# A change to a kernel

A Trainium2 kernel in raw Bass. Each change is traced through the code before it is run; then its result is given, and at the end why.

## The inputs

The reference program's inputs, by name, type and shape:

~~~text
x: float32 [4, 1024, 256]
ctx_1024: float32 [4, 77, 256]
L0_xattn_W: float32 [256, 256]
L0_xattn_b: float32 [256]
L0_ffn_w_router: float32 [256, 8]
L0_ffn_w1: float32 [8, 256, 1024]
L0_ffn_b1: float32 [8, 1024]
L0_ffn_w2: float32 [8, 1024, 256]
L0_ffn_b2: float32 [8, 256]
L1_xattn_Wk: float32 [256, 256]
L1_xattn_Wv: float32 [256, 256]
L1_xattn_bv: float32 [256]
L1_xattn_Wq: float32 [256, 256]
L1_xattn_bq: float32 [256]
L1_xattn_Wo: float32 [256, 256]
L1_xattn_bo: float32 [256]
L1_ffn_w_gate: float32 [1024, 256]
L1_ffn_w_up: float32 [1024, 256]
L1_ffn_w_down: float32 [256, 1024]
~~~

## The kernel

This version passes the check below. Parts that the changes do not touch are left out, as marked.

~~~python
from contextlib import ExitStack
import concourse.bass as bass
from concourse import mybir
ALU = mybir.AluOpType
ACT = mybir.ActivationFunctionType
AX = mybir.AxisListType
F32 = mybir.dt.float32
F16 = mybir.dt.float16
BF16 = mybir.dt.bfloat16
I32 = mybir.dt.int32
U32 = mybir.dt.uint32
P = 128
B, S, D = 4, 1024, 256
M = 77
E, TOP, H = 8, 2, 1024
KD, KH = D // P, H // P
TOK = B * S
ST, TJ = 2, 4
TILES = TOK // P
BLK = 256
NBLK = TOK * TOP // BLK + E - 1
REGION = TOK + BLK
NROW = 3 * KD + E * KH
LN_EPS = 1e-5
Q_EPS = 1e-5
STAGES = 4
MAGIC = 1.5 * 2.0 ** 23
class Order:
    def __init__(self, eng, sem):
        self.eng, self.sem, self.n = eng, sem, 0
    def did(self, instruction):
        self.n += 1
        instruction.then_inc(self.sem, 1)
    def sync(self):
        if self.n:
            self.eng.wait_ge(self.sem, self.n)
    def clear(self):
        self.sync()
        self.eng.sem_clear(self.sem)
        self.n = 0
def build(nc, x, ctx_in, w0, b0, wr, w1, b1, w2, b2, wk, wv, bv, wq, bq, wo, bo, wg, wu, wd, out):
# ... lines 42 to 44 left out
    sent = nc.dram_tensor("sent", (E * REGION, 2 * D), F16, kind="Internal").ap()
    made = nc.dram_tensor("made", (NBLK * BLK, D), F32, kind="Internal").ap()
    with ExitStack() as keep:
        def sb(name, shape, dt, stack=keep):
            return stack.enter_context(nc.sbuf_tensor(name, shape, dt))
        def sem(name):
            return keep.enter_context(nc.semaphore(name))
        def pair(name):
            return [sem(f"{name}{s}") for s in range(ST)]
        def pair_sb(name, shape, dt, stack):
            return [sb(f"{name}{s}", shape, dt, stack) for s in range(ST)]
        ps = keep.enter_context(nc.psum_tensor("ps", [P, 8, 512], F32))
        ident = sb("ident", [P, P], F32)
        ident16 = sb("ident16", [P, P], F16)
        identb = sb("identb", [P, P], BF16)
        ones = sb("ones", [P, P], F32)
        onesb = sb("onesb", [P, P], BF16)
        before = sb("before", [P, P], BF16)
# ... lines 63 to 65 left out
        ctx_sb = sb("ctx_sb", [M, B, D], F32)
        g0 = sb("g0", [P, KD, B * M], F32)
        c0 = sb("c0", [1, B * M], F32)
        g1 = sb("g1", [P, KD, B * M], F32)
        c1 = sb("c1", [1, B * M], F32)
        vo = sb("vo", [M, B, D], F32)
        bcols = sb("bcols", [P, NROW], F32)
        expert = sb("expert", [P, TILES * TOP], F32)
        weight = sb("weight", [P, TILES * TOP], F32)
        rank = sb("rank", [P, TILES * TOP], F32)
        y_slot = sb("y_slot", [P, TILES * TOP], U32)
        prior = sb("prior", [P, TJ + 1, E], BF16)
# ... lines 78 to 83 stand in the diff
        w2h = sb("w2h", [P, E * KH, D], F16, s12)
        w2l = sb("w2l", [P, E * KH, D], F16, s12)
        s0 = ExitStack()
# ... lines 87 to 97 left out
        ctxT = sb("ctxT", [P, KD, B * M], F32, s0)
        eoT = sb("eoT", [P, KD, B * M], F32, s0)
        kpT = sb("kpT", [P, KD, B * M], F32, s0)
        vpT = sb("vpT", [P, KD, B * M], F32, s0)
# ... lines 102 to 109 left out
        stage = [sb(f"stage{n}", [P, 1024], F32, s1) for n in range(STAGES)]
# ... lines 111 to 119 left out
        ex2 = pair_sb("ex2", [P, TJ * TOP], F32, s1)
        hot = pair_sb("hot", [P, TJ * TOP, E], F32, s1)
        picks = pair_sb("picks", [P, TJ, E], BF16, s1)
        pri = pair_sb("pri", [P, TJ, E], BF16, s1)
        prod = pair_sb("prod", [P, TJ * TOP, E], F32, s1)
        rk2 = pair_sb("rk2", [P, TJ * TOP], F32, s1)
# ... lines 126 to 143 stand in the diff
        bxT = sb("bxT", [P, 2 * KD, BLK], F16, s2)
        hid = sb("hid", [P, KH, BLK], F32, s2)
        hidh = sb("hidh", [P, KH, BLK], F16, s2)
        hidl = sb("hidl", [P, KH, BLK], F16, s2)
        by = sb("by", [P, 2, D], F32, s2)
        b2_sb = sb("b2_sb", [P, E, D], F32, s2)
        s2.close()
        s12.close()
        s3 = ExitStack()
        gy = sb("gy", [P, TJ * TOP, D], F32, s3)
# ... lines 154 to 167 stand in the diff
        pr3 = pair_sb("pr3", [P, TJ, M], F32, s3)
        prT3 = pair_sb("prT3", [M, TJ * P], F32, s3)
        stat3 = pair_sb("stat3", [P, TJ, 6], F32, s3)
        mv3 = pair_sb("mv3", [P, TJ, 2], F32, s3)
        nt3 = pair_sb("nt3", [P, 5, TJ], F32, s3)
        nmax3 = pair_sb("nmax3", [P, TJ], F32, s3)
        esum3 = pair_sb("esum3", [P, TJ], F32, s3)
        rinv3 = pair_sb("rinv3", [P, TJ], F32, s3)
        xmax = pair_sb("xmax", [P, TJ], F32, s3)
        xscale = pair_sb("xscale", [P, TJ], F32, s3)
        hfac = pair_sb("hfac", [P, 2, TJ], F32, s3)
        xq = pair_sb("xq", [P, TJ, D], BF16, s3)
        xqT = pair_sb("xqT", [P, KD, TJ * P], BF16, s3)
        relu = [sb(f"relu{n}", [P, H], F32, s3) for n in range(2)]
        hh = pair_sb("hh", [P, H], F32, s3)
        hr = pair_sb("hr", [P, H], F32, s3)
        hq = pair_sb("hq", [P, H], BF16, s3)
        hqT = pair_sb("hqT", [P, KH, P], BF16, s3)
        hm = pair_sb("hm", [P, 5, TJ], F32, s3)
        xo = pair_sb("xo", [P, TJ, D], F32, s3)
        s3.close()
        consts_made, pool_order, vec_order = sem("consts_made"), sem("pool_order"), sem("vec_order")
        ctx_in_sem, weights_in = sem("ctx_loaded"), sem("weights_loaded")
        setup_mm, setup_out, act_order = sem("setup_mm"), sem("setup_out"), sem("act_order")
        stage_full, high_done, low_done = (
            [sem(f"{name}{n}") for n in range(STAGES)] for name in ("stage_full", "high_done", "low_done"))
        x_in, ln1, xT1_mm, xT1, score_mm, score_max, probs = (
            pair(n) for n in ("x_in", "ln1", "xT1_mm", "xT1", "score_mm", "score_max", "probs"))
        probsT_mm, probsT, attn_mm, x1_made, x1_out, ln2 = (
            pair(n) for n in ("probsT_mm", "probsT", "attn_mm", "x1_made", "x1_out", "ln2"))
        xT2_mm, xT2, logit_mm, logit_max, gates, picked, rank_mm, placed, rows_sent = (
            pair(n) for n in ("xT2_mm", "xT2", "logit_mm", "logit_max", "gates", "picked", "rank_mm",
                              "placed", "rows_sent"))
        rows_free, ln1_rstd, ln2_rstd = pair("rows_free"), pair("ln1_rstd"), pair("ln2_rstd")
        zeros_made, count_mm, tables, pads_sent = sem("zeros_made"), sem("count_mm"), sem("tables"), sem("pads_sent")
        y_placed = sem("y_placed")
# ... lines 204 to 210 stand in the diff
        x1_in, x2_made, ln3_guess, ln3_rstd, ln3, xT3_mm, xT3_made, score3_mm, score3_max, probs3 = (
            pair(n) for n in ("x1_in", "x2_made", "ln3_guess", "ln3_rstd", "ln3", "xT3_mm", "xT3_made",
                              "score3_mm", "score3_max", "probs3"))
# ... lines 214 to 216 left out
        gate_mm, up_mm, relu_made, relu2_made, h_made, h_scale, h_round, hq_made, hqT_mm, hqT_made, down_mm = (
            sem(n) for n in ("gate_mm", "up_mm", "relu_made", "relu2_made", "h_made", "h_scale", "h_round", "hq_made",
                             "hqT_mm", "hqT_made", "down_mm"))
        xo_made, out_done = sem("xo_made"), pair("out_done")
        SMALL = 16 * 11
        SENT = 16 * TJ * TOP * B
        def bank_wide(s):
            return ps[:, 4 * s:4 * s + 2, :]
        def bank_c(s):
            return ps[:, 4 * s + 2, :]
        def bank_d(s):
            return ps[:, 4 * s + 3, :]
        def by_tile(ap, width):
            return ap.rearrange("p (j m) -> p j m", j=TJ)[:, :, 0:width]
        gate_ps = ps[:, 0:2, :].rearrange("p a n -> p (a n)")
        up_ps = ps[:, 2:4, :].rearrange("p a n -> p (a n)")
        turned_ps = ps[:, 4, :].bitcast(BF16)
        down_ps = ps[:, 5, 0:D]
        attn_ps = ps[:, 6:8, :]
        def phase1(unit, loop, start=None):
            if start:
                start()
            with loop(0, B - 1) as b:
                unit((b, 0), (b, 1), (b + 1, 0))
                unit((b, 1), (b + 1, 0), (b + 1, 1))
            unit((B - 1, 0), (B - 1, 1), None)
            unit((B - 1, 1), None, None)
        def phase3(unit, loop, start=None):
            if start:
                start()
            def nth(u, b=0):
                return (b + u // ST, u % ST) if not isinstance(b, int) or 0 <= b * ST + u < B * ST else None
# ... lines 249 to 251 left out
            with loop(0, B - 2) as b:
                unit_at(1, b)
                unit_at(2, b)
            for u in range(B * ST - 3, B * ST):
                unit_at(u)
        def tile_no(b, s, j):
            return b * (ST * TJ) + (s * TJ + j)
        def token_rows(rows_ap, b, s):
            return rows_ap[bass.ds(b * S + s * TJ * P, TJ * P), :].rearrange("(j p) d -> p j d", p=P)
        def block_rows(rows_ap, row):
            return rows_ap[bass.ds(row, BLK), :].rearrange("(h p) c -> p h c", p=P)
# ... lines 263 to 266 left out
                return bass.ds(e * KD + half, 1)
            return bass.ds(e * KH + half * (KH // 2), KH // 2)
        def staged(n, which):
# ... lines 270 to 275 stand in the diff
                sp.sem_inc(x1_out[s], 16)
            for n in range(STAGES):
                sp.sem_inc(low_done[n], 1)
# ... lines 279 to 281 left out
            for n, src in enumerate((b0, bq, bv)):
# ... lines 283 to 288 left out
            def load_x(b, s):
                sp.wait_ge(x1_out[s], 16 * b + 16)
                sp.dma_start(xa[s][:], token_rows(x_rows, b, s)).then_inc(x_in[s], 16)
            def load_piece(b, n):
                e_off, which, half = stage_piece(n)
                sp.wait_ge(low_done[n % STAGES], b * (8 // STAGES) + n // STAGES + 1)
# ... lines 295 to 298 left out
                sp.dma_start(staged(n, which), src).then_inc(stage_full[n % STAGES], 16)
            def sp_unit(routing, attention, first):
                b, s = routing
# ... lines 302 to 304 left out
                sp.dma_start(token_rows(x1_rows, b, s), xa[s][:]).then_inc(x1_out[s], 16)
# ... lines 306 to 308 left out
                load_piece(b, 4 * s + 2)
                load_piece(b, 4 * s + 3)
            def sp_start():
# ... lines 312 to 324 stand in the diff
                row = sp.value_load(block_row[0:1, bass.ds(n, 1)], min_val=0, max_val=E * REGION - BLK)
                sp.dma_start(bx[:], block_rows(sent, row)).then_inc(bx_in, 16)
            load_block(0)
            sp.dma_start(b2_sb[:].rearrange("p e n -> p (e n)"),
                         b2.rearrange("(a e) n -> a (e n)", a=1).to_broadcast([P, E * D])).then_inc(b2_in, 16)
            with sp.Fori(0, NBLK) as n:
                sp.wait_ge(bxT_mm, n + 1)
# ... lines 332 to 351 stand in the diff
            def x1_of(b, s):
                sp.dma_start(xe[s][:], token_rows(x1_rows, b, s)).then_inc(x1_in[s], 16)
            def sp_start():
# ... lines 355 to 363 left out
            outputs(B - 1, ST - 1)
            for s in range(ST):
                sp.wait_ge(out_done[s], 16 * B + 16)
        @block.gpsimd
        def _(pool):
            g = nc.gpsimd
            o = Order(pool, pool_order)
            g.memset(ident[:], 0.0)
            g.memset(before[:], 1.0)
            g.memset(ones[:], 1.0)
            g.memset(onesb[:], 1.0)
            g.memset(magic[:], MAGIC)
            g.memset(prior[:], 0.0)
            o.did(g.iota(iota8[:], [[1, E]], base=0, channel_multiplier=0, allow_small_or_imprecise_dtypes=True))
            o.sync()
            g.affine_select(out=ident[:], in_=ident[:], compare_op=ALU.not_equal, fill=1.0,
                            base=0, pattern=[[-1, P]], channel_multiplier=1)
            o.did(g.affine_select(out=before[:], in_=before[:], compare_op=ALU.is_gt, fill=0.0,
                                  base=0, pattern=[[1, P]], channel_multiplier=-1))
            o.sync()
            g.tensor_copy(ident16[:], ident[:])
# ... lines 385 to 390 stand in the diff
            def low_half(b, n):
                e_off, which, half = stage_piece(n)
                at = weight_at(which, half, b * 2 + e_off)
                hi, lo = ((w1h, w1l), (w2h, w2l))[which]
                pool.wait_ge(high_done[n % STAGES], b * (8 // STAGES) + n // STAGES + 1)
                g.tensor_tensor(lo[:, at, :], staged(n, which), hi[:, at, :], ALU.subtract)\
                 .then_inc(low_done[n % STAGES], 1)
            def send(s, ns):
                for n in ns:
                    g.indirect_dma_start(sent, bass.IndirectOffsetOnAxis(x_slot[s][:, n:n + 1], 0),
                                         rows[s][:, n // TOP, :], None).then_inc(rows_sent[s], 16)
            def pool_unit1(routing, attention, first):
                b, s = routing
# ... lines 404 to 406 left out
                pool.reg_add(turn[s], turn[s], 1)
                send(s, range(0, TJ * TOP // 2))
                low_half(b, 4 * s + 2)
                low_half(b, 4 * s + 3)
                send(s, range(TJ * TOP // 2, TJ * TOP))
# ... lines 412 to 425 stand in the diff
                pool.reg_add(counts[key], counts[key], step)
            for key, step in [("y_in", 16 * TJ * TOP), ("round", 1)] + \
                    [(f"{n}{s}", 16 if n == "x1" else 1) for n in ("x1", "g3", "g4") for s in range(ST)]:
                counts[key] = pool.alloc_register(f"next_{key}")
                pool.reg_mov(counts[key], step)
            def step(instruction):
                o.did(instruction)
                o.sync()
            def newton(b, s, guess, key, done):
                awaited(guess, 1, f"{key}{s}", b, b + 1)
                y, minus_half, t, off = (nt3[s][:, n, :] for n in (1, 2, 3, 4))
                for _ in range(3):
                    step(g.tensor_tensor(t, y, y, ALU.mult))
                    step(g.tensor_tensor(t, t, minus_half, ALU.mult))
                    step(g.tensor_scalar(t, t, 1.5, None, ALU.add))
                    step(g.tensor_tensor(y, y, t, ALU.mult))
                step(g.tensor_tensor(t, y, mv3[s][:, :, 0], ALU.mult))
                g.tensor_scalar(off, t, -1.0, None, ALU.mult).then_inc(done, 1)
            def places(b, s):
                at = bass.ds(b * (ST * TJ * TOP) + s * TJ * TOP, TJ * TOP)
                g.tensor_copy(y_wt[:], weight[:, at])
                step(g.tensor_copy(y_idx[:], y_slot[:, at]))
            def gather(ns):
                for n in ns:
                    g.indirect_dma_start(gy[:, n, :], None, made,
                                         bass.IndirectOffsetOnAxis(y_idx[:, n:n + 1], 0)).then_inc(y_in, 16)
            def weighted(b, s):
                awaited(y_in, 16 * TJ * TOP, "y_in", b, b * ST + s + 1)
                weights = y_wt[:].rearrange("p (n o) -> p n o", o=1).broadcast_to([P, TJ * TOP, D])
                step(g.tensor_tensor(gy[:], gy[:], weights, ALU.mult))
            def summed(b, s):
                both = gy[:].rearrange("p (j k) n -> p j k n", k=TOP)
                step(g.tensor_tensor(both[:, :, 0, :], both[:, :, 0, :], both[:, :, 1, :], ALU.add))
                awaited(x1_in[s], 16, f"x1{s}", b, b + 1)
                g.tensor_tensor(xe[s][:], xe[s][:], both[:, :, 0, :], ALU.add).then_inc(x2_made[s], 1)
# ... lines 461 to 466 stand in the diff
            def pool_unit(b, s, before_, second, first, prep):
                if prep:
                    places(*prep)
                    gather(range(0, TJ * TOP // 2))
                if first:
                    newton(*first, ln3_guess[s], "g3", ln3_rstd[s])
                if prep:
                    gather(range(TJ * TOP // 2, TJ * TOP))
# ... lines 475 to 479 left out
                if first or second:
                    o.clear()
            def pool_start():
                prepared(0, 0)
                newton(0, 0, ln3_guess[0], "g3", ln3_rstd[0])
                o.clear()
# ... lines 486 to 488 left out
                o.clear()
                prepared(1, 0)
                o.clear()
            phase3(pool_unit, pool.Fori, pool_start)
        @block.scalar
        def _(act):
            a = nc.scalar
            BM = B * M
# ... lines 497 to 499 left out
            def two_pieces(bank):
                return ps[:, bank, :].rearrange("p (k n) -> p k n", k=KD)
            act.wait_ge(weights_in, SMALL)
            out_of(1, ctxT[:], ps[:, 0:2, 0:BM])
# ... lines 504 to 521 left out
            a.activation(c0[:], ps[0:1, 6, 0:BM], ACT.Copy).then_inc(setup_out, 1)
            act.wait_ge(setup_mm, 11)
            a.activation(g1[:], ps[:, 2:4, 0:BM], ACT.Copy, scale=scale)
            a.activation(c1[:], ps[0:1, 7, 0:BM], ACT.Copy, scale=scale).then_inc(setup_out, 1)
            for h in range(2):
                out_of(12 + h, vo[:, 2 * h:2 * h + 2, :], ps[0:M, 4 + h, :].rearrange("p (b n) -> p b n", b=2))
            def high_half(b, n):
                e_off, which, half = stage_piece(n)
                at = weight_at(which, half, b * 2 + e_off)
                act.wait_ge(stage_full[n % STAGES], 16 * (b * (8 // STAGES) + n // STAGES) + 16)
                a.activation((w1h, w2h)[which][:, at, :], staged(n, which), ACT.Copy).then_inc(high_done[n % STAGES], 1)
# ... lines 533 to 564 left out
            def act_unit1(routing, attention, first):
                b, s = routing
# ... lines 567 to 581 left out
            def act_start1():
                norm1(0, 0)
                xT1_out(0, 0)
                exps1(0, 0)
# ... lines 586 to 591 stand in the diff
                act.wait_ge(rows_sent[s], SENT)
            with act.Fori(0, NBLK) as n:
                e = act.value_load(block_expert[0:1, bass.ds(n, 1)], min_val=0, max_val=E - 1)
                for c in range(KH):
                    act.wait_ge(hid_mm, KH * n + c + 1)
                    bias = bcols[:, bass.ds(e * KH + (3 * KD + c), 1)]
# ... lines 598 to 609 stand in the diff
            def xT3_out(b, s):
                act.wait_ge(xT3_mm[s], b + 1)
                a.activation(xT3[s][:], attn_ps, ACT.Copy).then_inc(xT3_made[s], 1)
# ... lines 613 to 670 left out
        def _(dve):
# ... lines 672 to 677 left out
            def row_factors(src, stat_, mv_, nt_, done):
# ... lines 679 to 701 left out
                v.scalar_tensor_tensor(off, mv_[:, :, 0], -1.0, y, ALU.mult, ALU.mult).then_inc(done, 1)
            def neg_max(dst, src, done):
                v.tensor_reduce(dst[:], src, AX.X, ALU.max, negate=True).then_inc(done, 1)
            dve.wait_ge(consts_made, 1)
# ... lines 706 to 734 left out
            def picked_experts(b, s):
                dve.wait_ge(gates[s], b + 1)
                o.did(v.reciprocal(rinv[s][:], esum[s][:]))
                o.sync()
                o.did(v.tensor_tensor(pe_[s][:], pe_[s][:], rinv[s][:].unsqueeze(2).to_broadcast([P, TJ, E]),
                                      ALU.mult))
                o.sync()
                for j in range(TJ):
                    last = v.max(top[s][:, j, :], pe_[s][:, j, :])
                o.did(last)
                o.sync()
                for j in range(TJ):
                    last = v.max_index(topi[s][:, j, :], top[s][:, j, :], pe_[s][:, j, :])
                o.did(last)
                o.sync()
                at = bass.ds((b * ST + s) * TJ * TOP, TJ * TOP)
                v.tensor_copy(weight[:, at].rearrange("p (j k) -> p j k", k=TOP), top[s][:, :, 0:TOP])
                o.did(v.tensor_copy(ex2[s][:].rearrange("p (j k) -> p j k", k=TOP), topi[s][:, :, 0:TOP]))
                o.sync()
                v.tensor_copy(expert[:, at], ex2[s][:])
                o.did(v.tensor_tensor(hot[s][:], iota8[:].unsqueeze(1).to_broadcast([P, TJ * TOP, E]),
                                      ex2[s][:].unsqueeze(2).to_broadcast([P, TJ * TOP, E]), ALU.is_equal))
                o.sync()
                pairs = hot[s][:].rearrange("p (j k) e -> p j k e", k=TOP)
                o.did(v.tensor_tensor(picks[s][:], pairs[:, :, 0, :], pairs[:, :, 1, :], ALU.add))
                for j in range(TJ):
                    o.sync()
                    o.did(v.tensor_tensor(prior[:, j + 1, :], prior[:, j, :], picks[s][:, j, :], ALU.add))
                o.sync()
                o.did(v.tensor_copy(pri[s][:], prior[:, 0:TJ, :]))
                o.sync()
                v.tensor_copy(prior[:, 0, :], prior[:, TJ, :]).then_inc(picked[s], 1)
            def places(b, s):
                dve.wait_ge(rank_mm[s], b + 1)
                ranks = bank_c(s)[:, 64:64 + TJ * E].rearrange("p (j e) -> p j e", j=TJ)
                o.did(v.tensor_tensor(prod[s][:].rearrange("p (j k) e -> p j k e", k=TOP),
                                      hot[s][:].rearrange("p (j k) e -> p j k e", k=TOP),
                                      ranks.unsqueeze(2).to_broadcast([P, TJ, TOP, E]), ALU.mult))
                o.sync()
                o.did(v.tensor_reduce(rk2[s][:], prod[s][:], AX.X, ALU.add))
                o.sync()
                at = bass.ds((b * ST + s) * TJ * TOP, TJ * TOP)
                o.did(v.tensor_copy(rank[:, at], rk2[s][:]))
                v.scalar_tensor_tensor(x_slot[s][:], ex2[s][:], float(REGION), rk2[s][:], ALU.mult, ALU.add)\
                 .then_inc(placed[s], 1)
            def dve_unit1(routing, attention, first):
                second_norm(*routing)
                sent_rows(*routing)
                if attention:
                    max1(*attention)
# ... lines 785 to 793 stand in the diff
                first_norm(0, 0)
                first_norm(0, 1)
                max1(0, 0)
                x1(0, 0)
                o.clear()
            phase1(dve_unit1, dve.Fori, dve_start1)
            def step(instruction):
# ... lines 801 to 808 stand in the diff
            step(v.memset(cum[:], 0.0))
            for e in range(E):
                step(v.tensor_tensor(cum[:, e + 1:e + 2], cum[:, e:e + 1], nb[:, e:e + 1], ALU.add))
            step(v.tensor_scalar(bexp[:, 0:1], cum[0:1, E:E + 1], 1.0, None, ALU.subtract))
            step(v.tensor_scalar(bnum[:], bnum[:], bexp[:, 0:1], None, ALU.min))
            NB1 = NBLK + 1
            step(v.tensor_tensor(bcmp[:], cum[0:1, 1:E + 1].unsqueeze(1).to_broadcast([1, NB1, E]),
                                 bnum[:].unsqueeze(2).to_broadcast([1, NB1, E]), ALU.is_le))
            v.tensor_reduce(bexp[:], bcmp[:], AX.X, ALU.add)
            step(v.tensor_tensor(bcnt[:], bcmp[:], nb[0:1, :].unsqueeze(1).to_broadcast([1, NB1, E]), ALU.mult))
            step(v.tensor_reduce(bcum[:], bcnt[:], AX.X, ALU.add))
# ... lines 820 to 826 stand in the diff
            step(v.tensor_tensor(yhot[:], iota8[:].unsqueeze(1).to_broadcast([P, NP_, E]),
                                 expert[:].unsqueeze(2).to_broadcast([P, NP_, E]), ALU.is_equal))
            step(v.tensor_tensor(yhot[:], yhot[:], cum[:, 0:E].unsqueeze(1).to_broadcast([P, NP_, E]), ALU.mult))
# ... lines 830 to 835 stand in the diff
                 .then_inc(bxT_made, 1)
            transposed_block(0)
            dve.wait_ge(b2_in, 16)
            o.clear()
            with dve.Fori(0, NBLK) as n:
                e = dve.value_load(block_expert[0:1, bass.ds(n, 1)], min_val=0, max_val=E - 1)
                for c in range(0, KH, 2):
                    dve.wait_ge(hid_made, KH * n + c + 2)
                    o.did(v.tensor_copy(hidh[:, c:c + 2, :], hid[:, c:c + 2, :]))
                    o.sync()
                    v.tensor_tensor(hidl[:, c:c + 2, :], hid[:, c:c + 2, :], hidh[:, c:c + 2, :], ALU.subtract)\
# ... lines 847 to 849 left out
                for h in range(2):
                    dve.wait_ge(by_mm, 2 * n + h + 1)
                    v.tensor_tensor(by[:, h, :], ps[:, 4 + h, 0:D],
                                    b2_sb[:, bass.ds(e, 1), :].rearrange("p a n -> p (a n)"), ALU.add)\
# ... lines 854 to 867 stand in the diff
                    if n < 2:
                        last = v.tensor_copy((wgT, wuT)[n][:, k, :], src)
                    else:
# ... lines 871 to 876 stand in the diff
                step(last)
                for j in range(TJ):
                    last = v.bn_aggr(mv3[s][:, j, :], stat3[s][:, j, :])
                step(last)
                ve, y, minus_half, t = (nt3[s][:, n, :] for n in range(4))
                step(v.tensor_scalar(ve, mv3[s][:, :, 1], LN_EPS, None, ALU.add))
                v.tensor_scalar(minus_half, ve, -0.5, None, ALU.mult)
                step(v.tensor_scalar(t.bitcast(I32), ve.bitcast(I32), 1, None, ALU.logical_shift_right))
                v.tensor_scalar(y.bitcast(I32), t.bitcast(I32), -1.0, float(0x5F3759DF), ALU.mult, ALU.add)\
                 .then_inc(done[s], 1)
            def ln3_stats(b, s):
                dve.wait_ge(x2_made[s], b + 1)
                stats(xe[s], s, ln3_guess)
# ... lines 890 to 892 left out
            def x3(b, s):
                dve.wait_ge(probs3[s], b + 1)
                o.did(v.reciprocal(rinv3[s][:], esum3[s][:]))
# ... lines 896 to 898 left out
                for j in range(TJ):
                    last = v.scalar_tensor_tensor(xc[s][:, j, :], out4[:, j, :], rinv3[s][:, j:j + 1],
                                                  xe[s][:, j, :], ALU.mult, ALU.add)
# ... lines 902 to 905 left out
            def row_scales(b, s):
                dve.wait_ge(ln4[s], b + 1)
                step(v.tensor_reduce(xmax[s][:], xn3[s][:], AX.X, ALU.max, apply_absolute_value=True))
                step(v.tensor_scalar(xmax[s][:], xmax[s][:], Q_EPS, None, ALU.max))
                step(v.reciprocal(xscale[s][:], xmax[s][:]))
                step(v.tensor_scalar(xscale[s][:], xscale[s][:], 127.0, None, ALU.mult))
                for j in range(TJ):
                    last = v.tensor_scalar(xn3[s][:, j, :], xn3[s][:, j, :], xscale[s][:, j:j + 1], MAGIC,
                                           ALU.mult, ALU.add)
                o.did(last)
            def row_integers(b, s):
                o.sync()
                v.tensor_scalar(xq[s][:], xn3[s][:], MAGIC, None, ALU.subtract).then_inc(xq_made[s], 1)
# ... lines 919 to 922 left out
            def x4(b, s, j):
                dve.wait_ge(down_mm, tile_no(b, s, j) + 1)
                v.scalar_tensor_tensor(xo[s][:, j, :], down_ps, hm[s][:, 4, j:j + 1], xc[s][:, j, :],
                                       ALU.mult, ALU.add).then_inc(xo_made, 1)
            def dve_unit(b, s, before_, second, first, prep):
                for j in range(TJ):
# ... lines 929 to 936 left out
                    v.tensor_tensor(hh[j % 2][:], relu[j % 2][:], up_ps, ALU.mult).then_inc(h_made, 1)
# ... lines 938 to 940 left out
                    step(v.tensor_scalar(lim, top_, hfac[s][:, 0, j:j + 1], Q_EPS, ALU.mult, ALU.max))
                    step(v.reciprocal(inv, lim))
                    v.tensor_scalar(fac, inv, 127.0, hfac[s][:, 0, j:j + 1], ALU.mult, ALU.mult).then_inc(h_scale, 1)
                    o.did(v.tensor_scalar(back, lim, 1.0 / 127.0, wmean[:, 2:3], ALU.mult, ALU.mult))
# ... lines 945 to 955 left out
                    v.tensor_scalar(hq[j % 2][:], hr[j % 2][:], MAGIC, None, ALU.subtract).then_inc(hq_made, 1)
                    if j == 1 and second:
                        ln4_stats(*second)
                    if j == 2 and second:
                        row_scales(*second)
# ... lines 961 to 966 stand in the diff
                ln4_stats(0, 0)
                ln3_stats(0, 1)
                row_scales(0, 0)
                row_integers(0, 0)
                max3(0, 1)
                o.clear()
            phase3(dve_unit, dve.Fori, dve_start)
            x4(B - 1, ST - 1, TJ - 1)
        @block.tensor
        def _(pe):
            BM = B * M
            for s in range(ST):
                pe.sem_inc(placed[s], 1)
            pe.sem_inc(by_made, 1)
            def mm(out_, lhsT, rhs, first, last):
                return nc.tensor.matmul(out_, lhsT, rhs, start=first, stop=last)
            def tr(out_, in_, identity):
                return nc.tensor.matmul(out_, in_, identity, start=True, stop=True, is_transpose=True)
            pe.wait_ge(consts_made, 1)
            pe.wait_ge(ctx_in_sem, 16)
            for k in range(KD):
                for b in range(B):
                    last = tr(ps[:, k, b * M:(b + 1) * M], ctx_sb[:, b, k * P:(k + 1) * P], ident[0:M, 0:M])
            last.then_inc(setup_mm, 1)
            pe.wait_ge(weights_in, SMALL)
            tr(ps[:, 6, 0:NROW], bcols_in[:], ident[0:NROW, 0:NROW]).then_inc(setup_mm, 1)
            for n, w in enumerate((w0_sb, wk_sb, wv_sb, wo_sb)):
                for k in range(KD):
                    for c in range(KD):
                        last = tr(ps[:, 2 + n, k * D + c * P:k * D + (c + 1) * P], w[:, c, k * P:(k + 1) * P], ident[:])
                last.then_inc(setup_mm, 1)
            def product(bank, w, rhs):
                for m in range(KD):
                    for k in range(KD):
                        last = mm(ps[:, bank + m, 0:BM], w[:, k, m * P:(m + 1) * P], rhs[:, k, :], k == 0, k == KD - 1)
# ... lines 1002 to 1027 left out
            def scores(bank, b, xT_, g_, c_):
                at = bass.ds(b * M, M)
# ... lines 1030 to 1060 left out
            def logits(b, s):
                pe.wait_ge(xT2[s], b + 1)
                for j in range(TJ):
                    for k in range(KD):
                        last = mm(bank_c(s)[:, j * E:(j + 1) * E], xT[s][:, k, j * P:(j + 1) * P], wr_sb[:, k, :],
                                  k == 0, k == KD - 1)
                last.then_inc(logit_mm[s], 1)
            def ranks(b, s):
                pe.wait_ge(picked[s], b + 1)
                dst = bank_c(s)[:, 64:64 + TJ * E]
                mm(dst, before[:], picks[s][:].rearrange("p j e -> p (j e)"), True, False)
                mm(dst, onesb[:], pri[s][:].rearrange("p j e -> p (j e)"), False, True).then_inc(rank_mm[s], 1)
            def pe_unit1(routing, attention, first):
# ... lines 1074 to 1076 left out
                turn2(*routing)
                if attention:
                    turn_probs1(*attention)
                logits(*routing)
                if attention:
                    attend1(*attention)
                ranks(*routing)
            def pe_start1():
                turn1(0, 0)
                scores1(0, 0)
                turn_probs1(0, 0)
                attend1(0, 0)
            phase1(pe_unit1, pe.Fori, pe_start1)
# ... lines 1090 to 1095 stand in the diff
            def transpose_block(n):
                pe.wait_ge(bx_in, 16 * n + 16)
                bank = ps[:, 6, :].bitcast(F16).rearrange("p (c n) -> p c n", c=2 * KD)
                for h in range(2):
                    for c in range(2 * KD):
                        last = tr(bank[:, c, h * P:(h + 1) * P], bx[:, h, c * P:(c + 1) * P], ident16[:])
                last.then_inc(bxT_mm, 1)
            transpose_block(0)
            with pe.Fori(0, NBLK) as n:
                e = pe.value_load(block_expert[0:1, bass.ds(n, 1)], min_val=0, max_val=E - 1)
                pe.wait_ge(bxT_made, n + 1)
                for c in range(KH):
                    if c >= 4:
                        pe.wait_ge(hid_made, KH * n + c - 3)
                    dst = ps[:, c % 4, 0:BLK]
                    cols = slice(c * P, (c + 1) * P)
                    for k in range(KD):
                        hi = w1h[:, bass.ds(e * KD + k, 1), cols].rearrange("p a n -> p (a n)")
                        lo = w1l[:, bass.ds(e * KD + k, 1), cols].rearrange("p a n -> p (a n)")
                        mm(dst, hi, bxT[:, k, :], k == 0, False)
                        mm(dst, hi, bxT[:, KD + k, :], False, False)
                        last = mm(dst, lo, bxT[:, k, :], False, k == KD - 1)
                    last.then_inc(hid_mm, 1)
                transpose_block(n + 1)
                pe.wait_ge(by_made, 2 * n + 1)
                for h in range(2):
                    dst = ps[:, 4 + h, 0:D]
                    rows_ = slice(h * P, (h + 1) * P)
                    for c in range(KH):
                        if h == 0 and c % 2 == 0:
                            pe.wait_ge(hid_split, KH // 2 * n + c // 2 + 1)
                        hi = w2h[:, bass.ds(e * KH + c, 1), :].rearrange("p a n -> p (a n)")
                        lo = w2l[:, bass.ds(e * KH + c, 1), :].rearrange("p a n -> p (a n)")
                        mm(dst, hidh[:, c, rows_], hi, c == 0, False)
# ... lines 1130 to 1150 stand in the diff
                pe.wait_ge(ln3[s], b + 1)
                transposed_tiles(s, xn3[s], ident[:], attn_ps).then_inc(xT3_mm[s], 1)
            def scores3(b, s):
# ... lines 1154 to 1161 left out
            def turn_integers(b, s):
                pe.wait_ge(xq_made[s], b + 1)
                transposed_tiles(s, xq[s], identb[:], turned_ps.rearrange("p (k n) -> p k n", k=KD))\
                    .then_inc(xqT_mm[s], 1)
            def turn_hidden(t, j):
                pe.wait_ge(hq_made, t + 1)
                for c in range(KH):
                    last = tr(turned_ps[:, c * P:(c + 1) * P], hq[j % 2][:, c * P:(c + 1) * P], identb[:])
                last.then_inc(hqT_mm, 1)
            def down(t, j):
# ... lines 1172 to 1174 left out
                for c in range(KH):
                    last = mm(down_ps, hqT[j % 2][:, c, :], wdT[:, c, :], c == 0, c == KH - 1)
                last.then_inc(down_mm, 1)
            def widened(dst, w, s, j):
                for half in range(2):
                    n = slice(half * 512, half * 512 + 512)
                    for k in range(KD):
                        last = mm(dst[:, n], xqT[s][:, k, j * P:(j + 1) * P], w[:, k, n], k == 0, k == KD - 1)
# ... lines 1183 to 1247 left out
~~~

## The check

Each version is built for the chip and then run in the instruction-level simulator with its race detector on. The run must end, and the outputs must be finite and agree with the reference within bounds. A version can fail by a data race, a semaphore race, a deadlock, NaN or inf, wrong values, a read of memory that it has not written, or a refusal by the build. The simulator fills memory that was never written with NaN and refuses most reads of bytes that still belong to an earlier tile.

## Change 1, to the kernel above

~~~diff
--- before.py
+++ after.py
@@ -78,6 +78,11 @@
         block_expert = sb("block_expert", [1, NBLK + 1], I32)
         block_row = sb("block_row", [1, NBLK + 1], I32)
         pad_row = sb("pad_row", [1, E], I32)
+        bnum = sb("bnum", [1, NBLK + 1], F32)
+        prow = sb("prow", [1, E], F32)
+        tsum = sb("tsum", [P, 3], F32)
+        tscale = sb("tscale", [P, 3], F32)
+        wmean = sb("wmean", [P, 3], F32)
         s12 = ExitStack()
         w1h = sb("w1h", [P, E * KD, H], F16, s12)
         w1l = sb("w1l", [P, E * KD, H], F16, s12)
@@ -126,18 +131,20 @@
         x_slot = pair_sb("x_slot", [P, TJ * TOP], U32, s1)
         zrow = sb("zrow", [P, 2, 2 * D], F16, s1)
         s1.close()
+        tern = [sb(f"tern{n}", [P, H // P * D], F32, s12) for n in range(3)]
+        ternq = [sb("ternq", [P, H // P * D], BF16, s12)[:]]
+        ternq += [tern[0][:].bitcast(BF16)[:, n * H // P * D:(n + 1) * H // P * D] for n in range(2)]
         st = ExitStack()
+        sb("still_sent", [P, 12 * 1024], mybir.dt.uint8, st)
         cnt = sb("cnt", [P, E], F32, st)
         nb = sb("nb", [P, E], F32, st)
         cum = sb("cum", [P, E + 1], F32, st)
         yhot = sb("yhot", [P, TILES * TOP, E], F32, st)
         ybase = sb("ybase", [P, TILES * TOP], F32, st)
-        bnum = sb("bnum", [1, NBLK + 1], F32, st)
         bcmp = sb("bcmp", [1, NBLK + 1, E], F32, st)
         bcnt = sb("bcnt", [1, NBLK + 1, E], F32, st)
         bexp = sb("bexp", [1, NBLK + 1], F32, st)
         bcum = sb("bcum", [1, NBLK + 1], F32, st)
-        prow = sb("prow", [1, E], F32, st)
         st.close()
         s2 = ExitStack()
         bx = sb("bx", [P, 2, 2 * D], F16, s2)
@@ -154,14 +161,9 @@
         y_idx = sb("y_idx", [P, TJ * TOP], U32, s3)
         y_wt = sb("y_wt", [P, TJ * TOP], F32, s3)
         xe = pair_sb("xe", [P, TJ, D], F32, s3)
-        tern = [sb(f"tern{n}", [P, H // P * D], F32, s3) for n in range(2)]
-        ternq = [sb(f"ternq{n}", [P, H // P * D], BF16, s3) for n in range(2)]
         wgT = sb("wgT", [P, KD, H], BF16, s3)
         wuT = sb("wuT", [P, KD, H], BF16, s3)
         wdT = sb("wdT", [P, KH, D], BF16, s3)
-        tsum = sb("tsum", [P, 3], F32, s3)
-        tscale = sb("tscale", [P, 3], F32, s3)
-        wmean = sb("wmean", [P, 3], F32, s3)
         xc = pair_sb("xc", [P, TJ, D], F32, s3)
         xn3 = pair_sb("xn3", [P, TJ, D], F32, s3)
         xT3 = pair_sb("xT3", [P, KD, TJ * P], F32, s3)
@@ -204,7 +206,8 @@
         bx_in, bxT_mm, bxT_made = sem("bx_in"), sem("bxT_mm"), sem("bxT_made")
         hid_mm, hid_made, hid_split = sem("hid_mm"), sem("hid_made"), sem("hid_split")
         b2_in, by_mm, by_made, by_out = sem("b2_in"), sem("by_mm"), sem("by_made"), sem("by_out")
-        tern_in = [sem(f"tern_in{n}") for n in range(2)]
+        tern_in = [sem(f"tern_in{n}") for n in range(3)]
+        pads_placed, tern_scaled = sem("pads_placed"), sem("tern_scaled")
         tern_sum, tern_total, tern_quant, tern_T, tern_out = (
             sem(n) for n in ("tern_sum", "tern_total", "tern_quant", "tern_T", "tern_out"))
         y_in, pool_order3 = sem("y_in"), sem("pool_order3")
@@ -270,6 +273,12 @@
             k = 1 if which == 0 else KH // 2
             return stage[n % STAGES][:].rearrange("p (k c) -> p k c", k=k)
         block = keep.enter_context(nc.Block())
+        def pads(eng, experts):
+            eng.wait_ge(zeros_made, 1)
+            eng.wait_ge(pads_placed, 1)
+            for e in experts:
+                row = eng.value_load(pad_row[0:1, e:e + 1], min_val=0, max_val=E * REGION - BLK)
+                eng.dma_start(block_rows(sent, row), zrow[:]).then_inc(pads_sent, 16)
         @block.sync
         def _(sp):
             for s in range(ST):
@@ -312,13 +321,18 @@
                 for s in range(ST):
                     load_x(0, s)
             phase1(sp_unit, sp.Fori, sp_start)
-            sp.wait_ge(zeros_made, 1)
-            sp.wait_ge(tables, 1)
-            for e in range(E):
-                row = sp.value_load(pad_row[0:1, e:e + 1], min_val=0, max_val=E * REGION - BLK)
-                sp.dma_start(block_rows(sent, row), zrow[:]).then_inc(pads_sent, 16)
+            for s in range(ST):
+                sp.wait_ge(x1_out[s], 16 * B + 16)
+                sp.wait_ge(picked[s], B)
+            for n, w in enumerate((wg, wu, wd)):
+                c = H // P if n < 2 else KD
+                sp.dma_start(tern[n][:].rearrange("p (c n) -> p c n", c=c), w.rearrange("(c p) n -> p c n", p=P))\
+                  .then_inc(tern_in[n], 16)
+            pads(sp, range(0, E // 2))
             for s in range(ST):
                 sp.wait_ge(rows_sent[s], SENT)
+            for n in range(STAGES):
+                sp.wait_ge(low_done[n], 8 // STAGES * B + 1)
             sp.wait_ge(pads_sent, 16 * E)
             sp.wait_ge(y_placed, 1)
             def load_block(n):
@@ -332,20 +346,9 @@
                 load_block(n + 1)
                 sp.wait_ge(by_made, 2 * n + 3)
                 sp.dma_start(block_rows(made, n * BLK), by[:]).then_inc(by_out, 16)
-            for s in range(ST):
-                sp.wait_ge(x1_out[s], 16 * B + 16)
             sp.wait_ge(by_out, 16 * NBLK + 16)
-            tern_src = [w.rearrange("(c p) n -> p c n", p=P) for w in (wg, wu, wd)]
-            def load_ternary(n):
-                c = H // P if n < 2 else KD
-                sp.dma_start(tern[n % 2][:].rearrange("p (c n) -> p c n", c=c), tern_src[n])\
-                  .then_inc(tern_in[n % 2], 16)
-            load_ternary(0)
-            load_ternary(1)
             for s in range(ST):
                 sp.dma_start(xe[s][:], token_rows(x1_rows, 0, s)).then_inc(x1_in[s], 16)
-            sp.wait_ge(tern_quant, 1)
-            load_ternary(2)
             def outputs(b, s):
                 sp.wait_ge(xo_made, tile_no(b, s, TJ - 1) + 1)
                 sp.dma_start(token_rows(out_rows, b, s), xo[s][:]).then_inc(out_done[s], 16)
@@ -385,6 +388,9 @@
             g.tensor_copy(identb[:], ident[:]).then_inc(consts_made, 1)
             pool.wait_ge(setup_out, 13)
             g.memset(zrow[:], 0.0).then_inc(zeros_made, 1)
+            g.iota(bnum[:], [[1, NBLK + 1]], base=0, channel_multiplier=0, allow_small_or_imprecise_dtypes=True)
+            g.iota(prow[:], [[REGION, E]], base=0, channel_multiplier=0, allow_small_or_imprecise_dtypes=True)\
+             .then_inc(consts_made, 1)
             turn = [pool.alloc_register(f"turn{s}") for s in range(ST)]
             for s in range(ST):
                 pool.reg_mov(turn[s], 2)
@@ -412,14 +418,18 @@
                 pool.wait_ge(rows_sent[s], 16 * TJ * TOP * b + 16 * TJ * TOP)
                 pool.sem_inc(rows_free[s], 1)
             phase1(pool_unit1, pool.Fori)
-            for s in range(ST):
-                pool.wait_ge(rows_sent[s], SENT)
-                pool.wait_ge(x1_out[s], 16 * B + 16)
-            g.iota(bnum[:], [[1, NBLK + 1]], base=0, channel_multiplier=0, allow_small_or_imprecise_dtypes=True)
-            g.iota(prow[:], [[REGION, E]], base=0, channel_multiplier=0, allow_small_or_imprecise_dtypes=True)\
-             .then_inc(consts_made, 1)
+            o = Order(pool, pool_order3)
+            pool.wait_ge(tern_scaled, 1)
+            for n in range(3):
+                w = tern[n][:]
+                o.did(g.tensor_scalar(w, w, tscale[:, n:n + 1], MAGIC, ALU.mult, ALU.add))
+                o.sync()
+                o.did(g.tensor_scalar(w, w, MAGIC - 1.0, MAGIC + 1.0, ALU.max, ALU.min))
+                o.sync()
+                g.tensor_scalar(ternq[n], w, MAGIC, None, ALU.subtract).then_inc(tern_quant, 1)
+                pool.wait_ge(tern_quant, n + 1)
+            o.clear()
             pool.wait_ge(by_out, 16 * NBLK + 16)
-            o = Order(pool, pool_order3)
             counts = {}
             def awaited(signal, step, key, b, nth):
                 pool.wait_ge(signal, step * nth if isinstance(b, int) else counts[key])
@@ -461,6 +471,11 @@
             def prepared(b, s):
                 places(b, s)
                 gather(range(TJ * TOP))
+                if (b, s) == (0, 0):
+                    pool.wait_ge(x2_made[s], 1)
+                    pool.reg_add(counts["y_in"], counts["y_in"], 16 * TJ * TOP)
+                    pool.reg_add(counts["x10"], counts["x10"], 16)
+                    return
                 weighted(b, s)
                 summed(b, s)
                 pool.wait_ge(x2_made[s], b + 1)
@@ -586,6 +601,12 @@
                 probsT_out(0, 0)
                 norm1(0, 1)
             phase1(act_unit1, act.Fori, act_start1)
+            for n in range(3):
+                act.wait_ge(tern_in[n], 16)
+                if n:
+                    act.wait_ge(tern_sum, n)
+                a.activation(ternq[0], tern[n][:], ACT.Abs, accum_out=tsum[:, n:n + 1]).then_inc(tern_sum, 1)
+            pads(act, range(E // 2, E))
             act.wait_ge(y_placed, 1)
             act.wait_ge(tables, 1)
             for s in range(ST):
@@ -598,12 +619,6 @@
                     act.wait_ge(tables, 1)
                     a.activation(hid[:, c, :], ps[:, c % 4, 0:BLK], ACT.Gelu_apprx_tanh, bias=bias)\
                      .then_inc(hid_made, 1)
-            for n in range(3):
-                act.wait_ge(tern_in[n % 2], 16 * (n // 2 + 1))
-                if n == 2:
-                    act.wait_ge(tern_T, 1)
-                a.activation(ternq[n % 2][:], tern[n % 2][:], ACT.Abs, accum_out=tsum[:, n:n + 1])\
-                 .then_inc(tern_sum, 1)
             def normalised(b, s, rstd, done):
                 act.wait_ge(rstd[s], b + 1)
                 scaled_rows(xn3[s], (xe if rstd is ln3_rstd else xc)[s], nt3[s], done[s])
@@ -785,9 +800,9 @@
                 if first:
                     first_norm(*first)
                 gate_max(*routing)
+                picked_experts(*routing)
                 if attention:
                     x1(*attention)
-                picked_experts(*routing)
                 places(*routing)
                 o.clear()
             def dve_start1():
@@ -801,8 +816,11 @@
                 o.did(instruction)
                 o.sync()
             dve.wait_ge(consts_made, 2)
+            for n in range(2):
+                dve.wait_ge(low_done[n], 8 // STAGES * B + 1)
             dve.wait_ge(count_mm, 1)
             step(v.tensor_copy(cnt[:], ps[:, 0, 0:E]))
+            v.tensor_tensor(pad_row[:], prow[:], cnt[0:1, :], ALU.add).then_inc(pads_placed, 1)
             step(v.tensor_scalar(nb[:], cnt[:], 1.0 / BLK, 0.5 - 0.5 / BLK, ALU.mult, ALU.add))
             step(v.tensor_scalar(nb[:], nb[:], MAGIC, None, ALU.add))
             step(v.tensor_scalar(nb[:], nb[:], MAGIC, None, ALU.subtract))
@@ -820,7 +838,6 @@
             v.tensor_copy(block_expert[:], bexp[:])
             step(v.tensor_tensor(bnum[:], bnum[:], bcum[:], ALU.subtract))
             step(v.tensor_scalar(bnum[:], bnum[:], float(BLK), None, ALU.mult))
-            v.tensor_tensor(pad_row[:], prow[:], cnt[0:1, :], ALU.add)
             v.scalar_tensor_tensor(block_row[:], bexp[:], float(REGION), bnum[:], ALU.mult, ALU.add)\
              .then_inc(tables, 1)
             NP_ = TILES * TOP
@@ -830,6 +847,9 @@
             step(v.tensor_reduce(ybase[:], yhot[:], AX.X, ALU.add))
             v.scalar_tensor_tensor(y_slot[:], ybase[:], float(BLK), rank[:], ALU.mult, ALU.add).then_inc(y_placed, 1)
             dve.wait_ge(y_placed, 1)
+            dve.wait_ge(tern_total, 1)
+            step(v.tensor_scalar(wmean[:], ps[:, 7, 0:3], 1.0 / (D * H), Q_EPS, ALU.mult, ALU.max))
+            v.reciprocal(tscale[:], wmean[:]).then_inc(tern_scaled, 1)
             def transposed_block(n):
                 dve.wait_ge(bxT_mm, n + 1)
                 v.tensor_copy(bxT[:], ps[:, 6, :].bitcast(F16).rearrange("p (c n) -> p c n", c=2 * KD))\
@@ -854,14 +874,6 @@
                      .then_inc(by_made, 1)
                 o.clear()
             for n in range(3):
-                dve.wait_ge(tern_total, n + 1)
-                c = slice(n, n + 1)
-                step(v.tensor_scalar(wmean[:, c], ps[:, 7, 0:1], 1.0 / (D * H), Q_EPS, ALU.mult, ALU.max))
-                step(v.reciprocal(tscale[:, c], wmean[:, c]))
-                w = tern[n % 2][:]
-                step(v.tensor_scalar(w, w, tscale[:, c], MAGIC, ALU.mult, ALU.add))
-                step(v.tensor_scalar(w, w, MAGIC - 1.0, MAGIC + 1.0, ALU.max, ALU.min))
-                v.tensor_scalar(ternq[n % 2][:], w, MAGIC, None, ALU.subtract).then_inc(tern_quant, 1)
                 dve.wait_ge(tern_T, n + 1)
                 for k in range(KD):
                     src = ps[:, 5 + k, :].bitcast(BF16)
@@ -871,6 +883,17 @@
                         last = v.tensor_copy(wdT[:, :, k * P:(k + 1) * P], src.rearrange("p (c n) -> p c n", c=KH))
                 last.then_inc(tern_out, 1)
             o.clear()
+            def first_sum():
+                dve.wait_ge(y_in, 16 * TJ * TOP)
+                dve.wait_ge(x1_in[0], 16)
+                for k in range(TOP):
+                    for j in range(TJ):
+                        n = j * TOP + k
+                        last = v.scalar_tensor_tensor(xe[0][:, j, :], gy[:, n, :], y_wt[:, n:n + 1],
+                                                      xe[0][:, j, :], ALU.mult, ALU.add)
+                    if k < TOP - 1:
+                        step(last)
+                last.then_inc(x2_made[0], 1)
             def stats(src, s, done):
                 for j in range(TJ):
                     last = v.bn_stats(stat3[s][:, j, :], src[:, j, :])
@@ -961,6 +984,7 @@
                 o.sync()
                 o.clear()
             def dve_start():
+                first_sum()
                 ln3_stats(0, 0)
                 max3(0, 0)
                 x3(0, 0)
@@ -1090,6 +1114,8 @@
             for s in range(ST):
                 pe.wait_ge(placed[s], B + 1)
             mm(ps[:, 0, 0:E], onesb[:], prior[:, 0, :], True, True).then_inc(count_mm, 1)
+            pe.wait_ge(tern_sum, 3)
+            mm(ps[:, 7, 0:3], ones[:], tsum[:], True, True).then_inc(tern_total, 1)
             pe.wait_ge(tables, 1)
             for n in range(STAGES):
                 pe.wait_ge(low_done[n], 8 // STAGES * B + 1)
@@ -1130,21 +1156,16 @@
                         mm(dst, hidh[:, c, rows_], lo, False, False)
                         last = mm(dst, hidl[:, c, rows_], hi, False, c == KH - 1)
                     last.then_inc(by_mm, 1)
+            pe.wait_ge(by_made, 2 * NBLK + 1)
+            pe.wait_ge(bxT_made, NBLK + 1)
             for n in range(3):
-                pe.wait_ge(tern_sum, n + 1)
-                if n:
-                    pe.wait_ge(tern_quant, n)
-                else:
-                    pe.wait_ge(by_made, 2 * NBLK + 1)
-                    pe.wait_ge(bxT_made, NBLK + 1)
-                mm(ps[:, 7, 0:1], ones[:], tsum[:, n:n + 1], True, True).then_inc(tern_total, 1)
                 pe.wait_ge(tern_quant, n + 1)
                 if n:
                     pe.wait_ge(tern_out, n)
                 for k in range(KD):
                     for c in range(KH):
                         at = c * D + k * P if n < 2 else k * H + c * P
-                        last = tr(ps[:, 5 + k, :].bitcast(BF16)[:, c * P:(c + 1) * P], ternq[n % 2][:, at:at + P], identb[:])
+                        last = tr(ps[:, 5 + k, :].bitcast(BF16)[:, c * P:(c + 1) * P], ternq[n][:, at:at + P], identb[:])
                 last.then_inc(tern_T, 1)
             pe.wait_ge(tern_out, 3)
             def turn3(b, s):
~~~

### Trace

1. Diff in order.
 - SBUF: `bnum`, `prow`, `tsum`, `tscale`, `wmean` move to `keep`. Three `tern` and one `ternq` go into `s12` after `s1.close()`; `ternq[1:]` are views of `tern[0]`. `st` starts with a 12 KiB `still_sent`.
 - Semaphores: third `tern_in`, `pads_placed`, `tern_scaled`.
 - `pads` is split between sync and scalar. Sync loads the ternary weights right after phase 1; its `tables` wait goes.
 - Pool: early `iota`s, quantisation moved there, `prepared(0, 0)` shortened.
 - Scalar: Abs sums before the blocks.
 - Vector: `picked_experts` before `x1`, `low_done` waits, early `pad_row`, one scale computation, `first_sum`.
 - Tensor: one `[P,3]` total in bank 7, transposes after the blocks.

2. Space. `s12` weights take 4*32768 = 131072 bytes. `tern` takes 24576 and `ternq` 4096, giving 159744. `s2` is bx 2048 + bxT 2048 + hid 8192 + hidh 4096 + hidl 4096 + by 2048 + b2_sb 8192 = 30720. Printed `keep`: six constants 2048, ctx_sb 4096, g0/g1 4928, c0/c1 2464, vo 4096, bcols 280, four tables of 256 = 1024, prior 80, block tables 320, pad_row 32, new 228, total 19596. Sum is 210060. The Trainium skill's SBUF page leaves 224 - 16, about 208 KiB, which is above this sum; in lines 63-65 `iota8`, `magic` and `wr_sb` (about 100 bytes if `[P, KD, E]`) may stand. `st` is about 17.6 KiB, below `s2`. It fits on the printed lines.

3. Does `tern` land on live phase 1 data? It covers offsets 0 to 24 KiB of the old `s1`, with `ternq` at 24 to 28 KiB. Sync first waits `x1_out[s]` at 80 and `picked[s]` at 4, so the x1 stores and routing up to picks have ended. `still_sent` spans 28 to 40 KiB, and the new `st` data spans about 40 to 45.2 KiB. The vector engine waits `low_done[0..1]` at 8//4*4+1 = 9, matching one seed and eight pieces. The names at these offsets stand in lines 102-109, left out; the waits fit a layout with rows under `still_sent` and stages 0 and 1 after it. That cannot be confirmed.

4. `s2` against what is still live: before `load_block(0)` sync waits both `rows_sent`, all four `low_done` at 9, `pads_sent` 128 and `y_placed`. That covers rows, stages, `zrow` and `yhot`. The b2 load follows. Closed.

5. Does sync read `block_row` unwaited now that `tables` is gone? `block_row` is written on the vector engine before the `yhot` steps and the instruction that increments `y_placed`. The Trainium skill's tensor-engine page calls this queue strict FIFO, and each step waits on its own completion. `y_placed` therefore follows `block_row`.

6. Pads. `pad_row` reads `prow`, `cnt`; `consts_made` 2 covers `prow`, and step covers `cnt`. Pads may now run beside indirect sends. Expert e's pad starts at `e*REGION+cnt` and ends at most at `(e+1)*REGION`; the sends use ranks below cnt. No byte is shared. Scalar issues 4 and sync 4, and the sole wait of 128 needs all eight. `zeros_made` is waited by both.

7. Can moving `picked_experts` ahead of `x1` close a cycle? It needs `gates`, from `logit_max`, from `logits`; PE issues `logits` before `attend1`, and `x1` is only the other stage's attention. Scalar's unit order, lines 567-581, is left out. Can PE then run past `ranks` and hit a bank that `x1` reads? For unit (b,0), `x1` is (b,1). The next unit's `turn2(b,1)` needs its ln2, which needs x1. Scores for (b+1,0) use s=0 banks. A turn for (b+1,1) needs `xa[1]` reloaded after `x1_out[1]`. Nothing printed collides.

8. Ternary sums. Scalar waits `tern_in[n]` at 16, and rewrites `ternq[0]` after `tern_sum` n. PE waits 3, then writes bank 7; vector reads `ps[:, 7, 0:3]` after `tern_total`. `wmean` is stepped, then `tscale` increments `tern_scaled`. No cycle: sync's loads and scalar's sums precede their pads, and vector gives `pads_placed` and `tables` before asking for `tern_total`.

9. Pool quantisation. n=0 writes `ternq[0]` from `tern[0]` and waits `tern_quant` 1. n=1 writes elements 0:2048 of the bf16 view of `tern[0]`, n=2 writes 2048:4096. `tern[0]`'s last read is n=0's, complete by then. PE's reads of the halves wait `tern_quant` 2 and 3. Operands are all SBUF, so Pool can access them; the fp32 constants MAGIC±1 are exact. The results match the old formula.

10. Transposes into banks 5 and 6 wait `by_made` 2*39+1 = 79 and `bxT_made` 40. Vector then writes `wgT` and others over `w1h` space, which PE finished reading before. Does `s3` reach `tern`? Its printed buffers come to about 110 KiB, under 128 KiB, so phase 3 leaves `tern` alone even before `tern_T` 3.

11. `gy` gathers and `xe` loads wait `by_out` 16*39+16; the last block's stores imply that its weight reads are done, so overlaying `w1h` is safe.

12. `first_sum`: `y_in` 128 is met only by the first eight gathers, because Pool then waits `x2_made[0]` 1. `y_wt` was completed before those gathers through `step`. k=0 adds index 0,2,4,6, `step(last)`, then k=1 adds 1,3,5,7: the old weighted pair sum plus x1. `x2_made[0]` becomes 1 by vector, and Pool's b=1 increment comes later. The skipped `awaited` calls are matched by `counts["y_in"]` += 128 and `counts["x10"]` += 16. Vector reaches `first_sum` after `tern_out`, whose inputs Pool supplied earlier, so no cycle forms.

13. `pool_order3` is cleared after its own count is waited, and the same `Order` continues from 0. `bnum` and `prow` now live in `keep`, so writing them during phase 1 hits no stage buffer.

14. The riskiest access is the early `tern` load over old `s1` bytes, ordered by the `x1_out` and `picked` waits; its neighbours are guarded by `low_done` and `still_sent`. The layout itself is partly unprinted, so a data race remains the chief alternative. Every printed path closes, and the forecast is a pass.

Verdict before the run: it passes the check (chance of passing: 79 in 100).

### Result

The version passed the check.

## Why change 1 passed

A near version failed with a data race:

~~~text
RaceCondition: Single-core race (core 0)
WRITE(b2_sb) without proper synchronization with prior op READ(stage2) which is Pool instruction #110, but this WRITE is only synchronized with Pool instructions through #105. The current op is SDMA packets on HWDGE queue of SP (qSPDynamicHW) engines 0,1,2,3,4,5,6,7,8,9,10,11,12,13,14,15 (#68 on engine 0).
Prior Instruction I-623 :  PL TensorTensor wait:S[high_done2]>=8 out=[dt.float16@w2l_set+14336:[[16384, 128], [1, 1024]]] in=[dt.float32@stage2_set:[[1024, 128], [1, 1024]], dt.float16@w2h_set+14336:[[16384, 128], [1, 1024]]] op=AluOpType.subtract  update:S[low_done2]++1
[cut]
~~~

From that version to this one:

~~~diff
--- before.py
+++ after.py
@@ -332,4 +332,6 @@
             for s in range(ST):
                 sp.wait_ge(rows_sent[s], SENT)
+            for n in range(STAGES):
+                sp.wait_ge(low_done[n], 8 // STAGES * B + 1)
             sp.wait_ge(pads_sent, 16 * E)
             sp.wait_ge(y_placed, 1)
~~~

The easiest break is reuse of the old staging memory. `b2_sb` lies over `stage2`, which Pool still reads in its last `low_half` on that stage. In the original kernel the two `g.iota` calls stood after `phase1(pool_unit1, pool.Fori)` on Pool. `dve.wait_ge(consts_made, 2)` therefore put `tables` and `y_placed`, and through them sync, behind every subtraction.

The change moves the iotas ahead of phase 1, so that cover is gone. The vector engine's own `low_done` loop is `range(2)` and reaches only stages 0 and 1.

Sync now waits `low_done[n], 8 // STAGES * B + 1` for all four stages: 9, one seed plus eight pieces. The near version lacks exactly these two lines. Its message names WRITE(`b2_sb`) against READ(`stage2`) by Pool #110, I-623, with synchronization only through #105. I-623 is the subtraction that increments `low_done2`.

The deciding rule comes from the message and the code: a DMA that overwrites reused bytes needs a wait that covers their last compute reader on another engine. `y_placed` and `rows_sent` did not supply one for this read.

On a chip. No chip run of this version is shown, and a pass in the simulator leaves that open.

The trace in hindsight. The forecast was right. Step 4 decided it, naming "all four `low_done` at 9" before the block and `b2_sb` loads; 8 // 4 * 4 + 1 is 9. It did not say that the moved iotas had carried this order before.

Step 2 is false in "`st` is about 17.6 KiB": the buffers sum to 12288 + 5284 = 17572 bytes, 17.2 KiB. Step 10 is false in "about 110 KiB": the printed `s3` buffers come to about 107.3 KiB. Neither touches a conclusion.

Steps 2, 3 and 7 rested partly on left-out lines: remaining `keep` buffers, the early `s1` layout and scalar's unit order. The pass settles the space doubt, and on the simulated run the layout and order doubts.

To carry over. When a change moves an instruction whose semaphore increment also ordered later memory reuse behind an engine's earlier reads, list those reads and check that each new writer of the bytes waits for all of them, every staging buffer included.
